# Layer norm, multi-head retention and a routed top-two mixture-of-experts MLP

A Trainium2 kernel in raw Bass, and a series of changes to it. Each change is traced through the code, then its result is given.

The kernel normalises 2048 tokens, runs a 16-head retention over eight sequences of 256 tokens, and adds the output of two experts per token. Python code fills five queues (`pe`, `act`, `dve`, `pool`, `sp`); `emit` writes each out as one engine's stream, with `wait_ge` on counted semaphores where an op lists a need, and each DMA counts 16. The first loop runs blocks b = 0 to 7; in it the generator `disp` is advanced by `next` calls and slips the routing arithmetic, which ends in the index tables `gidx` and `sidx`, between the attention steps. PSUM bank `ps[6]` is shared: columns 0:256 take `cross` and `av`, columns 256:392 are `psd`. The second loop, with the first gathers and first layers issued ahead of it and the last tile's third layer and scatter after it, takes 39 expert tiles through gather, three layers and a scatter with add, and many attention buffers lie in regions that expert weights fill later.

## The inputs

The reference program's inputs, by name, type and shape:

~~~text
L0_attn_x: float32 [8, 256, 128]
L0_attn_WQ: float32 [16, 8, 128]
L0_attn_WK: float32 [16, 8, 128]
L0_attn_WV: float32 [16, 8, 128]
L0_attn_WO: float32 [128, 128]
L0_attn_gamma: float32 [128]
L0_attn_beta: float32 [128]
L0_ffn_expert_tokens: float32 [8, 128]
L0_ffn_W1: float32 [8, 128, 512]
L0_ffn_b1: float32 [8, 512]
L0_ffn_W2: float32 [8, 512, 512]
L0_ffn_b2: float32 [8, 512]
L0_ffn_W3: float32 [8, 512, 128]
L0_ffn_b3: float32 [8, 128]
~~~

## The kernel

This version passes the check below.

~~~python
import numpy as np
import concourse.bass as bass
from concourse import mybir
F32 = mybir.dt.float32
F32R = mybir.dt.float32r
BF16 = mybir.dt.bfloat16
I32 = mybir.dt.int32
U32 = mybir.dt.uint32
ALU = mybir.AluOpType
ACT = mybir.ActivationFunctionType
AX = mybir.AxisListType
NTOK, D, HID, NEXP = 2048, 128, 512, 8
NTT = NTOK // 128
NB, SEQ, NHEAD = 8, 256, 16
NT = 39
NTP = 40
LATE = 3
C_ID, C_MASK, C_BLK, C_CEN = 0, 128, 256, 384
C_TAB = 512
C_P = 1536
C_IT = 1537
C_K = 1577
C_L = 1593
C_G = 1657
C_REP = 1661
C_N = 2173
B_IO, B_TRI, B_ONE, B_LM = 0, 128, 256, 384
B_N = 448
def constants():
    c = np.zeros((128, C_N), np.float32)
    p = np.arange(128)
    c[:, C_ID:C_ID + 128] = np.eye(128)
    c[:, C_MASK:C_MASK + 128] = p[None, :] >= p[:, None]
    same = (p[:, None] // 8) == (p[None, :] // 8)
    c[:, C_BLK:C_BLK + 128] = same
    c[:, C_CEN:C_CEN + 128] = np.eye(128) - same / 8.0
    ex = np.arange(0, 8, 2, dtype=np.float32) / np.float32(8)
    angle = np.power(np.float32(10.0), np.float32(-4.0) * ex).astype(np.float32)
    pos = np.arange(SEQ, dtype=np.float32)
    ang = (pos[None, :] * angle[(p % 8) // 2][:, None]).astype(np.float32).astype(np.float64)
    sgn = np.where(p % 2 == 0, -1.0, 1.0)[:, None]
    g = (1.0 - 2.0 ** (-5.0 - (p // 8)))[:, None]
    up, down = g ** pos[None, :], g ** -pos[None, :].astype(np.float64)
    for n, t in enumerate((np.cos(ang) * up, np.sin(ang) * sgn * up, np.cos(ang) * down, np.sin(ang) * sgn * down)):
        c[:, C_TAB + 256 * n:C_TAB + 256 * (n + 1)] = t
    c[:, C_P] = p
    c[:, C_IT:C_IT + NTP] = np.arange(NTP)
    c[:, C_K:C_K + 16] = 128 * np.arange(16)
    c[:, C_G:C_G + 4] = (p[:, None] // 32) == np.arange(4)[None, :]
    e = np.arange(8)
    c[:, C_L:C_L + 64] = (e[None, :] < e[:, None]).reshape(1, 64)
    m, part, u = p // 32, (p // 8) % 4, p % 8
    for n, use in enumerate((part < 2, part >= 2, part % 2 == 0, part % 2 == 1)):
        c[:, C_REP + 128 * n:C_REP + 128 * (n + 1)] = ((p[:, None] % 32) == (8 * m + u)[None, :]) & use[None, :]
    b = np.zeros((128, B_N), np.float32)
    b[:, B_IO:B_IO + 128] = p[None, :]
    b[:, B_TRI:B_TRI + 128] = p[:, None] < p[None, :]
    b[:, B_ONE:B_ONE + 128] = 1
    b[:, B_LM:B_LM + 64] = (e[None, :] < e[:, None]).reshape(1, 64)
    return c, b
class Queue:
    def __init__(self, sem):
        self.sem, self.n, self.ops = sem, 0, []
    def __call__(self, fn, *needs, sig=True):
        self.ops.append((fn, [x for x in needs if x is not None], sig))
        if sig:
            self.n += 1
            return (self.sem, self.n)
    def dma(self, fn, done, *needs):
        self.ops.append((fn, [x for x in needs if x is not None], done.sem))
        done.n += 16
        return (done.sem, done.n)
    def emit(self, eng):
        seen = {}
        for fn, needs, sig in self.ops:
            for sem, value in (x for n in needs for x in (n if isinstance(n, list) else [n])):
                if seen.get(sem.name, 0) < value:
                    eng.wait_ge(sem, value)
                    seen[sem.name] = value
            ins = fn()
            if sig is True:
                ins.then_inc(self.sem, 1)
            elif sig is not False:
                ins.then_inc(sig, 16)
class DmaSem:
    def __init__(self, sem):
        self.sem, self.n = sem, 0
def moe_retention_kernel(nc, x, wqkv, wvo, gb, etokT, w1, w2, w3, b1t, b23, cf, cb, out):
    def at(name, cols, dt, off, parts=128):
        return nc.alloc_sbuf_tensor_at(name, [parts, cols], dt, offset=off)
    R0 = 16512
    W2H, W2L = R0, R0 + 65536
    W1O, W3O = R0 + 131072, R0 + 147456
    B2O, B3O = R0 + 163840, R0 + 180224
    F0 = R0 + 184320
    w2h = at("w2h", 8 * 2048, F32R, W2H)
    w2l = at("w2l", 8 * 2048, F32R, W2L)
    w1s = at("w1s", 8 * 512, F32, W1O)
    w3s = at("w3s", 8 * 512, F32, W3O)
    b2s = at("b2s", 8 * 512, F32, B2O)
    b3s = at("b3s", 8 * 128, F32, B3O)
    o = F0
    ident = at("ident", 128, F32, o); o += 512
    gidx = at("gidx", NTP, U32, o); o += 160
    sidx = at("sidx", NTP, U32, o); o += 160
    ex = at("ex", NTP, F32, o); o += 160
    exi = at("exi", NTP, I32, o); o += 160
    b1s = at("b1s", 32, F32, o); o += 128
    stg = [at(f"stg{i}", 512, F32, o + 2048 * i) for i in range(4)]; o += 8192
    G0 = o
    xg = [at(f"xg{i}", 128, F32, o + p) for i, p in enumerate((1536, 512, 1024, 0))]; o += 2048
    xf = [at(f"xf{i}", 128, F32, o + 512 * i) for i in range(2)]; o += 1024
    w1c = at("w1c", 512, F32, o); o += 2048
    g1 = at("g1", 512, F32, o); o += 2048
    h1h = at("h1h", 512, F32R, o); o += 2048
    h1l = at("h1l", 512, F32R, o); o += 2048
    g2 = at("g2", 512, F32, o); o += 2048
    h2t = [at(f"h2t{i}", 512, F32, o + 2048 * i) for i in range(2)]; o += 4096
    ys = [at(f"ys{i}", 128, F32, o + 512 * i) for i in range(2)]; o += 1024
    assert o <= 229368
    o = G0
    cs = at("cs", 384, F32, o); o += 1536
    small = at("small", C_REP - C_P, F32, o); o += 512
    cbs = at("cbs", B_N, BF16, o); o += 896
    wq = at("wq", 512, F32, o); o += 2048
    et = at("et", 8, F32, o); o += 32
    mv = at("mv", 32, F32, o); o += 128
    st = at("st", 96, F32, o); o += 384
    vs = at("vs", 128, F32, o); o += 512
    qr = [at("qr0", 256, F32, o), at("qr1", 256, F32, o + 1024)]; o += 2048
    kr = [at("kr0", 256, F32, o), at("kr1", 256, F32, o + 1024)]; o += 2048
    qh = at("qh", 256, F32R, o); o += 1024
    rstd = at("rstd", 16, F32, o); o += 64
    o += 32
    wv = at("wv", 256, F32, o); o += 1024
    gbt = at("gbt", 2, F32, o); o += 32
    xr = [at(f"xr{i}", 256, F32, o + 1024 * i) for i in range(2)]; o += 2048
    rt = at("rt", 256, F32, o); o += 1024
    sq = at("sq", 256, F32, o); o += 1024
    rn = at("rn", 256, F32, o); o += 1024
    ob = at("ob", 256, F32, o); o += 1024
    vr = at("vr", 32, F32, o); o += 128
    eps = at("eps", 1, F32, o); o += 32
    nb = at("nb", 16, F32, o); o += 64
    assert o <= 229368, o
    A0 = W2H + 40960
    B0 = W2L + 40960
    C0, D0, E0 = W3O + 10240, B2O, W1O + 10240
    o = A0
    oh = [at(f"oh{i}", 128, BF16, o + 256 * i) for i in range(8)]; o += 2048
    bt = at("bt", 16 * NTP, BF16, o); o += 1280
    s1 = at("s1", 128, F32, A0)
    cm = at("cm", 128, F32, A0 + 512)
    sc = at("sc", 128, F32, A0 + 1024)
    s0 = at("s0", 128, F32, A0 + 1536)
    msk = at("msk", 128, BF16, A0 + 2048)
    ne = at("ne", 8, F32, A0 + 2304)
    ce = at("ce", 8, F32, A0 + 2336)
    be = at("be", 8, F32, A0 + 2368)
    dst = at("dst", 32, F32, A0 + 2400)
    dsi = at("dsi", 32, I32, A0 + 2528)
    dhi = at("dhi", 32, I32, A0 + 2656)
    dlo = at("dlo", 32, I32, A0 + 2784)
    dtf = at("dtf", 32, F32, o); o += 128
    dpf = at("dpf", 32, F32, o); o += 128
    tbh = at("tbh", 2 * NTP, F32, o); o += 320
    tbg = at("tbg", NTP, F32, o); o += 160
    tbe = at("tbe", NTP, F32, o - 480 - 256)
    assert o <= A0 + 4096
    xnt = at("xnt", 2048, F32, A0 + 4096)
    pt = [at(f"pt{i}", 512, F32, A0 + 12288 + 2048 * i) for i in range(6)]
    qx = at("qx", 4096, F32R, B0)
    xn = at("xn", 2048, F32, A0 + 12288)
    kst = [at(f"kst{i}", 1024, F32R, B0 + 16384 + 4096 * i) for i in range(2)]
    gt = at("gt", 1024, BF16, W1O)
    eq = at("eq", 1024, BF16, W1O + 2048)
    vm = [at(f"vm{i}", 640, F32, C0 + 2560 * i) for i in range(2)]
    kt = at("kt", 128, F32, C0 + 5120)
    smt = at("smt", 128, F32, C0 + 5632)
    tab = at("tab", 1024, F32, D0)
    tmp = at("tmp", 512, F32, E0)
    tmp2 = at("tmp2", B_N, F32, A0 + 1536)
    repf = at("repf", 512, F32, A0 + 12288 + 10240)
    repm = at("repm", 2048, F32R, D0 + 4096)
    ql = at("ql", 256, F32R, E0 + 2048)
    kh = at("kh", 256, F32R, E0 + 4096)
    kl = at("kl", 256, F32R, E0 + 5120)
    ps = [nc.alloc_psum_tensor(f"ps{i}", [128, 512], F32) for i in range(8)]
    xnd = nc.dram_tensor("xnd", (NTOK, D), F32, kind="Internal").ap()
    cmask, cblk, ccen = (cs[:, 128 * i:128 * i + 128] for i in range(3))
    pcol = small[:, C_P - C_P:C_P - C_P + 1]
    iot = small[:, C_IT - C_P:C_IT - C_P + NTP]
    grp = lambda g: small[:, C_G - C_P + g:C_G - C_P + g + 1]
    k128 = small[:, C_K - C_P:C_K - C_P + 16]
    lm8 = small[:, C_L - C_P:C_L - C_P + 64]
    b_io, b_tri, b_one = (cbs[:, 128 * i:128 * i + 128] for i in range(3))
    b_lm = cbs[:, B_LM:B_LM + 64]
    S = lambda name: nc.alloc_semaphore(name)
    pe, act, dve, pool, sp = (Queue(S(f"q_{n}")) for n in ("pe", "act", "dve", "pool", "sp"))
    d_const, d_x, d_xn = DmaSem(S("d_const")), DmaSem(S("d_x")), DmaSem(S("d_xn"))
    d_bias, d_w1, d_w3, d_b2 = DmaSem(S("d_bias")), DmaSem(S("d_w1")), DmaSem(S("d_w3")), DmaSem(S("d_b2"))
    d_xr = [DmaSem(S(f"d_xr{i}")) for i in range(2)]
    d_stg = [DmaSem(S(f"d_stg{i}")) for i in range(4)]
    d_g = [DmaSem(S(f"d_g{i}")) for i in range(4)]
    d_s = DmaSem(S("d_s"))
    V, A, G, T = nc.vector, nc.scalar, nc.gpsimd, nc.tensor
    r3 = lambda ap, a, b: ap.rearrange("p (a b) -> p a b", a=a, b=b)
    xt = x.rearrange("(t p) d -> p t d", p=128)
    xv = xn[:].rearrange("p (t d) -> p t d", d=128)
    d_x4 = [DmaSem(S(f"d_x{i}")) for i in range(4)]
    e_x = []
    for i in range(4):
        e_x.append(sp.dma(lambda i=i: nc.sync.dma_start(xv[:, 4 * i:4 * i + 4, :], xt[:, 4 * i:4 * i + 4, :]), d_x4[i]))
    d_id, d_w = DmaSem(S("d_id")), DmaSem(S("d_w"))
    for done, dst_, src_ in ((d_id, ident[:], cf[:, 0:128]), (d_w, wq[:], wqkv), (d_w, small[:], cf[:, C_P:C_REP]),
                             (d_w, repf[:], cf[:, C_REP:C_N]), (d_w, tab[:], cf[:, C_TAB:C_TAB + 1024]),
                             (d_const, et[:], etokT), (d_const, wv[:], wvo), (d_const, tmp2[:], cb),
                             (d_const, cs[:], cf[:, 128:512]), (d_const, gbt[:], gb), (d_bias, b1s[:], b1t),
                             (d_bias, b3s[:], b23[:, 4096:5120].partition_broadcast(128))):
        e = act.dma(lambda a=dst_, b=src_: nc.scalar.dma_start(a, b), done)
        if done is d_id:
            e_id = e
        elif done is d_w:
            e_w = e
        elif done is d_const:
            e_c = e
        else:
            e_b = e
    for c in range(2):
        e_vz = pool(lambda c=c: G.memset(vm[c][:], 0.0))
    e_qz = pool(lambda: G.memset(qx[:].bitcast(F32), 0.0))
    def load1(es, *needs):
        return act.dma(lambda: nc.scalar.dma_start(w1s[:].rearrange("p (e k) -> p e k", e=8)[:, es],
                                                   w1[es].rearrange("e p k -> p e k")), d_w1, *needs)
    def load3(es, *needs):
        return act.dma(lambda: nc.scalar.dma_start(
            w3s[:].rearrange("p (e c k) -> p e c k", e=8, c=4)[:, es].rearrange("p e c k -> p (e c) k"),
            w3[es].rearrange("e (c p) k -> p (e c) k", p=128)), d_w3, *needs)
    w2src = w2.rearrange("e (c p) k -> e c p k", p=128)
    pieces = []
    for e in range(8):
        for c in range(4):
            pieces.append((w2src[e, c], w2h[:, e * 2048 + c * 512:][:, 0:512], w2l[:, e * 2048 + c * 512:][:, 0:512]))
    last_lo = [None] * 4
    staged = [0]
    highs, lows = {}, {}
    EARLY = 4 * (8 - LATE)
    RING = EARLY + 4
    d_raw = [DmaSem(S(f"d_raw{i}")) for i in range(4)]
    def load(i):
        loaded.append(sp.dma(lambda: nc.sync.dma_start(stg[i % 4][:], pieces[i][0]), d_stg[i % 4], last_lo[i % 4]))
    def high_part(i, *needs, on=None):
        src, hi, lo = pieces[i]
        raw = stg[i % 4][:] if i < RING else lo.bitcast(F32)
        eng, copy = on or (act, A.copy)
        highs[i] = eng(lambda: copy(hi, raw), loaded[i], *needs)
    def low_part(i, *needs, on=None):
        src, hi, lo = pieces[i]
        raw = stg[i % 4][:] if i < RING else lo.bitcast(F32)
        eng, sub = on or (dve, V.tensor_tensor)
        lows[i] = eng(lambda: sub(lo, raw, hi, ALU.subtract), highs[i], *needs)
        if i < RING:
            last_lo[i % 4] = lows[i]
    def stage():
        i = staged[0]
        staged[0] += 1
        high_part(i)
        low_part(i, on=(pool, G.tensor_tensor))
        if i + 4 < RING:
            load(i + 4)
    def load_raw(*needs):
        for j in range(4):
            e, c = divmod(RING + 2 * j, 4)
            dst = w2l[:, e * 2048 + c * 512:][:, 0:1024].bitcast(F32)
            loaded.extend(2 * [sp.dma(lambda e=e, c=c, dst=dst: nc.sync.dma_start(
                r3(dst, 2, 512), w2src[e, c:c + 2].rearrange("c p k -> p c k")), d_raw[j], *needs)])
    loaded = []
    dve(lambda: V.memset(eps[:], 1e-5))
    mvv = mv[:].rearrange("p (t k) -> p t k", k=2)
    psd = ps[6][:, 256:392]
    e_sd, e_xn, e_xt = [], [], []
    def stats(g):
        for t in range(4 * g, 4 * g + 4):
            e = dve(lambda t=t: V.bn_stats(st[:, 6 * t:6 * t + 6], xn[:, 128 * t:128 * t + 128]), e_x[g])
        for t in range(4 * g, 4 * g + 4):
            e = dve(lambda t=t: V.bn_aggr(mv[:, 2 * t:2 * t + 2], st[:, 6 * t:6 * t + 6]), e)
        e_sd.append(act(lambda: A.activation(rstd[:, 4 * g:4 * g + 4], mvv[:, 4 * g:4 * g + 4, 1], ACT.Sqrt,
                                             bias=eps[:]), e))
    def normalise(g):
        gs = slice(4 * g, 4 * g + 4)
        e = dve(lambda: V.reciprocal(rstd[:, gs], rstd[:, gs]), e_sd[g])
        e_nb = dve(lambda: V.scalar_tensor_tensor(nb[:, gs], mvv[:, gs, 0], -1.0, rstd[:, gs], ALU.mult, ALU.mult), e)
        for t in range(4 * g, 4 * g + 4):
            c = slice(128 * t, 128 * t + 128)
            if t % 2:
                e_xn.append(act(lambda t=t, c=c: A.activation(xn[:, c], xn[:, c], ACT.Identity, bias=nb[:, t:t + 1],
                                                              scale=rstd[:, t:t + 1]), e_nb))
            else:
                e_xn.append(dve(lambda t=t, c=c: V.tensor_scalar(xn[:, c], xn[:, c], mv[:, 2 * t:2 * t + 1],
                                                                 rstd[:, t:t + 1], ALU.subtract, ALU.mult), e))
    def transpose_x(g):
        bank = ps[(3, 4, 7, 2)[g]]
        for t in range(4 * g, 4 * g + 4):
            e = pe(lambda t=t: T.transpose(bank[:, 128 * (t % 4):128 * (t % 4) + 128],
                                           xn[:, 128 * t:128 * t + 128], ident[:]), e_xn[t], e_id)
        e_xt.append(act(lambda: A.copy(xnt[:, 512 * g:512 * g + 512], bank[:]), e))
    def expert_scores(g):
        for t in range(4 * g, 4 * g + 4):
            e = pe(lambda t=t: T.matmul(psd[:, 8 * t:8 * t + 8], xnt[:, 128 * t:128 * t + 128], et[:],
                                        start=True, stop=True, skip_group_check=True), e_xt[g], e_c)
        return e
    def rep_groups(gs, eng, mul):
        for g in gs:
            e = eng(lambda g=g: mul(r3(repm[:], 4, 512)[:, :, 128 * g:128 * g + 128], r3(repf[:], 4, 128), grp(g)), e_w)
        return e
    def halve_bias():
        return pool(lambda: G.tensor_scalar(b3s[:], b3s[:], 0.5, None, ALU.mult), e_b)
    state = {}
    def dispatch():
        def step(fn, *needs):
            state["e"] = dve(fn, state.get("e"), *needs)
        scv = r3(sc[:], 16, 8)
        s_oth = scv.unsqueeze(2).to_broadcast([128, 16, 8, 8])
        s_own = scv.unsqueeze(3).to_broadcast([128, 16, 8, 8])
        four = lambda a: a.rearrange("p (t e f) -> p t e f", t=16, e=8)
        step(lambda: V.tensor_copy(sc[:], psd[:, 0:128]), e_sc)
        step(lambda: V.tensor_tensor(four(gt[:]), s_oth, s_own, ALU.is_gt))
        yield
        step(lambda: V.tensor_tensor(four(eq[:]), s_oth, s_own, ALU.is_equal))
        step(lambda: V.tensor_tensor(r3(eq[:], 16, 64), r3(eq[:], 16, 64),
                                     b_lm.unsqueeze(1).to_broadcast([128, 16, 64]), ALU.mult), e_cb)
        step(lambda: V.tensor_tensor(gt[:], gt[:], eq[:], ALU.add))
        step(lambda: V.tensor_reduce(s0[:], r3(gt[:], 128, 8), AX.X, ALU.add))
        R["gt"] = state["e"]
        step(lambda: V.tensor_scalar(msk[:], s0[:], 2.0, None, ALU.is_lt))
        yield
        e_m = state["e"]
        mv3 = r3(msk[:], 16, 8)
        pe(lambda: T.matmul(psd[:, 0:128], b_tri, msk[:], start=True, stop=False, skip_group_check=True), e_m, sig=False)
        for t in range(16):
            e_p = pe(lambda t=t: T.matmul(
                r3(psd[:, 8 * (t + 1):136], 16 - t, 8), b_one,
                mv3[:, t:t + 1, :].to_broadcast([128, 16 - t, 8]), start=False, stop=(t == 15), skip_group_check=True))
        step(lambda: V.tensor_copy(ne[:], psd[:, 128:136]), e_p)
        step(lambda: V.tensor_tensor(r3(cm[:], 8, 16), ne[:].unsqueeze(2).to_broadcast([128, 8, 16]),
                                     k128.unsqueeze(1).to_broadcast([128, 8, 16]), ALU.is_gt))
        step(lambda: V.tensor_reduce(ce[:], r3(cm[:], 8, 16), AX.X, ALU.add))
        step(lambda: V.tensor_tensor(r3(cm[:, 0:64], 8, 8), ce[:].unsqueeze(1).to_broadcast([128, 8, 8]),
                                     r3(lm8, 8, 8), ALU.mult))
        step(lambda: V.tensor_reduce(be[:], r3(cm[:, 0:64], 8, 8), AX.X, ALU.add))
        step(lambda: V.scalar_tensor_tensor(r3(s0[:], 16, 8), be[:].unsqueeze(1).to_broadcast([128, 16, 8]), 128.0,
                                            r3(psd[:, 0:128], 16, 8), ALU.mult, ALU.add))
        R["psd"] = state["e"]
        yield
        step(lambda: V.scalar_tensor_tensor(s1[:], s0[:], 1.0, msk[:], ALU.add, ALU.mult))
        step(lambda: V.tensor_reduce(dst[:, 0:16], r3(s1[:], 16, 8), AX.X, ALU.max))
        step(lambda: V.tensor_scalar(dst[:, 0:16], dst[:, 0:16], -1.0, None, ALU.add))
        step(lambda: V.scalar_tensor_tensor(s1[:], s0[:], -8192.0, msk[:], ALU.add, ALU.mult))
        step(lambda: V.tensor_reduce(dst[:, 16:32], r3(s1[:], 16, 8), AX.X, ALU.min))
        step(lambda: V.tensor_scalar(dst[:, 16:32], dst[:, 16:32], 8192.0, None, ALU.add))
        step(lambda: V.tensor_copy(dsi[:], dst[:]))
        step(lambda: V.tensor_scalar(dhi[:], dsi[:], 7, None, ALU.logical_shift_right))
        step(lambda: V.tensor_scalar(dlo[:], dsi[:], 127, None, ALU.bitwise_and))
        step(lambda: V.tensor_copy(dtf[:], dhi[:]))
        step(lambda: V.tensor_copy(dpf[:], dlo[:]))
        yield
        step(lambda: V.memset(ex[:], 0.0))
        for e_ in range(1, 8):
            step(lambda e_=e_: V.scalar_tensor_tensor(ex[:], iot, be[:, e_:e_ + 1], ex[:], ALU.is_ge, ALU.add))
        step(lambda: V.tensor_copy(exi[:], ex[:]))
        yield
        yield
        e0, used = state["e"], None
        bt3 = bt[:].rearrange("p (i k c) -> p i k c", i=8, k=2)
        for j in range(4):
            i8 = slice(8 * j, 8 * j + 8)
            for i in range(8 * j + 4, 8 * j + 8):
                e_oh = pool(lambda i=i: G.tensor_scalar(oh[i % 8][:], b_io, dpf[:, i:i + 1], None, ALU.is_equal),
                            used, e0)
            yield
            t1 = iot[:, 8 * (j % 2) + 1:8 * (j % 2) + 9]
            e = dve(lambda i8=i8: V.tensor_tensor(bt3[:, :, 1, :], iot.unsqueeze(1).to_broadcast([128, 8, NTP]),
                                                  dtf[:, i8].unsqueeze(2).to_broadcast([128, 8, NTP]), ALU.is_equal),
                    e0, used)
            dve(lambda t1=t1: V.tensor_tensor(bt3[:, :, 0, :], bt3[:, :, 1, :],
                                              t1.unsqueeze(2).to_broadcast([128, 8, NTP]), ALU.mult), e)
            e = dve(lambda: V.tensor_scalar(bt3[:, :, 1, :], bt3[:, :, 1, :], pcol, None, ALU.mult), e)
            for i in range(8 * j, 8 * j + 4):
                e = dve(lambda i=i: V.tensor_scalar(oh[i % 8][:], b_io, dpf[:, i:i + 1], None, ALU.is_equal), used)
            yield
            for i in range(8 * j, 8 * j + 8):
                used = pe(lambda i=i: T.matmul(r3(psd[:, 0:2 * NTP], 2, NTP), oh[i % 8][:], bt3[:, i % 8],
                                               start=(i % 8 == 0), stop=(i % 8 == 7),
                                               skip_group_check=True), e, e_oh, R.get("rt"))
            if j == 0:
                R["psd"] = dve(lambda: V.tensor_copy(tbh[:], psd[:, 0:2 * NTP]), used)
            else:
                R["psd"] = dve(lambda: V.tensor_tensor(tbh[:], tbh[:], psd[:, 0:2 * NTP], ALU.add), used, R["psd"])
            yield
        state["e"] = R["psd"]
        step(lambda: V.tensor_scalar(tbg[:], tbh[:, 0:NTP], -1.0, 0.0, ALU.add, ALU.max))
        step(lambda: V.scalar_tensor_tensor(tbg[:], tbg[:], 128.0, tbh[:, NTP:2 * NTP], ALU.mult, ALU.add))
        step(lambda: V.tensor_copy(gidx[:], tbg[:]))
        step(lambda: V.tensor_scalar(tbe[:], tbh[:, 0:NTP], 0.0, 4096.0, ALU.is_equal, ALU.mult))
        step(lambda: V.tensor_tensor(tbe[:], tbe[:], tbg[:], ALU.add))
        step(lambda: V.tensor_copy(sidx[:], tbe[:]))
        yield
    disp = dispatch()
    ov = out.rearrange("(b c p) d -> b p c d", p=128, c=2)
    xrv = x.rearrange("(b c p) d -> b p c d", p=128, c=2)
    mm = lambda o_, l, r, s=True, p=True: T.matmul(o_, l, r, start=s, stop=p, skip_group_check=True)
    R = {}
    d_ob = DmaSem(S("d_ob"))
    tabv = {0: tab[:, 0:512], 1: tab[:, 512:1024]}
    def proj(b, n):
        xs = xnt[:, 256 * b:256 * b + 256]
        for k in range(2):
            R["proj", n, b] = pe(lambda k=k: mm(ps[n][:, 256 * k:256 * k + 256], wq[:, 256 * n + 128 * k:256 * n + 128 * k + 128], xs),
                   R.get(("qx", 0, b - 1)) if n == 0 else R.get(("kst", 0, b - 1)), e_xt[b // 2], e_w)
    def rotate(b, n):
        dstb = (qr, kr)[n][b % 2]
        hi, lo = ((qh, ql), (kh, kl))[n]
        e = dve(lambda: V.tensor_tensor(tmp[:], ps[n][:], tabv[n], ALU.mult), R["proj", n, b], e_w, R.get("tmp"))
        R["tmp"] = R["rot", n, b] = dve(lambda: V.tensor_tensor(dstb[:], tmp[:, 0:256], tmp[:, 256:512], ALU.add), e,
                                        R.get(("cross", b - 2)), R.get(("kt", b - 2)))
        e = act(lambda: A.copy(hi[:], dstb[:]), R["tmp"], R.get(("rep", n, b - 1)))
        R["lo", n, b] = pool(lambda: G.tensor_tensor(lo[:], dstb[:], hi[:], ALU.subtract), e, R.get(("rep", n, b - 1)))
    def stack(b, n):
        hi, lo = ((qh, ql), (kh, kl))[n]
        bank = ((ps[0], ps[5]), (ps[1], ps[0]))[n]
        free = (R["kst", 1, b], R.get(("qx", 1, b - 1))) if n == 0 else (R["rot", 1, b], R["rot", 0, b])
        for g in range(4):
            cols = slice(256 * (g // 2), 256 * (g // 2) + 256)
            for k, (src, s_) in enumerate(((hi, True), (lo, False))):
                w = repm[:, 1024 * n + 512 * k + 128 * g:1024 * n + 512 * k + 128 * g + 128]
                e = pe(lambda g=g, src=src, s_=s_, w=w, cols=cols: mm(bank[g % 2][:, cols], w, src[:], s_, not s_),
                       R["lo", n, b], free[g % 2], e_rep)
            R["rep", n, g, b] = R["rep", n, b] = e
    def unstack_k(b):
        for i, bank, eng, copy in ((0, ps[1], act, A.copy), (1, ps[0], dve, V.tensor_copy)):
            R["kst", i, b] = eng(lambda i=i, bank=bank, copy=copy: copy(
                kst[b % 2][:].rearrange("p (j i c) -> p j i c", j=2, i=2)[:, :, i, :], r3(bank[:], 2, 256)),
                                 R["rep", 1, 2 + i, b], R.get(("sc", b - 2)))
    def unstack_q(b, i):
        qv = qx[:].rearrange("p (j i m c) -> p j i m c", j=2, i=2, m=4)
        R["qx", i, b] = []
        for eng, copy, ms in ((act, A.copy, (0, 1)), (dve, V.tensor_copy, (2, 3))):
            for m in ms:
                rows = slice(32 * m, 32 * m + 32)
                e = eng(lambda m=m, rows=rows, copy=copy: copy(
                    qv[rows, :, i, m, :], r3(ps[(0, 5)[i]][rows, :], 2, 256)),
                    R["rep", 0, 2 + i, b], R.get(("sc", b - 1)), e_qz)
            R["qx", i, b].append(e)
    def projv(b):
        for c in range(2):
            R["v", b] = pe(lambda c=c: mm(ps[2][:, 128 * c:128 * c + 128],
                                          xnt[:, 256 * b + 128 * c:256 * b + 128 * c + 128], wv[:, 0:128]),
                           R.get(("smt", b - 1)), R.get(("vm", b - 1)), e_xt[3], e_c)
    def unpackv(b):
        for c in range(2):
            R["vm", b] = act(lambda c=c: A.copy(
                vm[c][:].rearrange("p (g m u) -> p g m u", g=4, m=4)[:, :, :, 0:8],
                ps[2][:, 128 * c:128 * c + 128].rearrange("p (g m u) -> p g m u", g=4, m=4)),
                R["v", b], R.get(("av", b - 1)), e_vz)
        R["vs", b] = act(lambda: A.copy(vs[:], ps[2][:, 0:128]), R["v", b], R.get(("s", b - 1)))
    def ktrans(b):
        e = pe(lambda: T.transpose(ps[2][:, 256:384], kr[b % 2][:, 0:128], ident[:]), R["rot", 1, b], R["vs", b])
        R["kt", b] = act(lambda: A.copy(kt[:], ps[2][:, 256:384]), e, R.get(("s", b - 1)))
    def smat(b):
        R["s", b] = pe(lambda: mm(ps[2][:, 384:512], kt[:], vs[:]), R["kt", b])
        R["smt", b] = dve(lambda: V.tensor_tensor(smt[:], ps[2][:, 384:512], cblk, ALU.mult), R["s", b],
                          R.get(("cross", b - 1)))
    def score(b, i):
        c, g = divmod(i, 4)
        n = 8 * b + i
        bank, p = 3 + n % 2, pt[n % 6]
        qv = qx[:].rearrange("p (g m c i) -> p g m c i", g=4, m=4, c=2)
        R["sc", b] = pe(lambda: mm(r3(ps[bank][:], 4, 128), kst[b % 2][:, 256 * g + 128 * c:256 * g + 128 * c + 128],
                                   qv[:, g, :, c, :]),
                        R["qx", g % 2, b], R["kst", g % 2, b], R.get(("evac", n - 2)), e_xt[n % 2])
        if i in (1, 2, 7):
            e = R["evac", n] = act(lambda: A.copy(p[:], ps[bank][:]), R["sc", b], R.get(("avn", n - 6)), e_rep, e_st, e_c)
            R["p", n] = pool(lambda: G.affine_select(out=r3(p[:], 4, 128), in_=r3(p[:], 4, 128),
                                                     compare_op=ALU.is_ge, fill=0.0, base=0,
                                                     pattern=[[0, 4], [1, 128]], channel_multiplier=-1), e)
        else:
            R["p", n] = R["evac", n] = dve(lambda: V.tensor_tensor(
                r3(p[:], 4, 128), r3(ps[bank][:], 4, 128), cmask.unsqueeze(1).to_broadcast([128, 4, 128]), ALU.mult),
                R["sc", b], R.get(("avn", n - 6)), e_rep, e_st, e_c)
    def cross(b):
        R["cross", b] = pe(lambda: mm(ps[6][:, 128:256], smt[:], qr[b % 2][:, 128:256], True, False), R["smt", b],
                           R.get(("rt", b - 1)), R.get("psd"))
    def av(b, c):
        for m in range(4):
            for g in range(4):
                n = 8 * b + 4 * c + g
                e = pe(lambda m=m, g=g, n=n: mm(ps[6][32 * g:32 * g + 32, 128 * c:128 * c + 128],
                                                vm[c][:, 160 * g + 32 * m:160 * g + 32 * m + 32],
                                                pt[n % 6][:, 128 * m:128 * m + 128], c == 0 and m == 0, m == 3),
                       R["p", n], R["vm", b], R.get(("rt", b - 1)), R.get("psd"))
                R["avn", n] = R["av", b] = e
    def evac(b):
        R["rt"] = R["rt", b] = act(lambda: A.copy(rt[:], ps[6][:, 0:256]), R["av", b], R.get(("cen", b - 1)))
    def centre(b):
        for c in range(2):
            e = pe(lambda c=c: mm(ps[7][:, 128 * c:128 * c + 128], rt[:, 128 * c:128 * c + 128], ccen),
                   R["rt", b], R.get(("base", b - 1)))
        R["cen", b] = e
        e = act(lambda: A.activation(sq[:], ps[7][:, 0:256], ACT.Square), e, R.get(("y", b - 1)))
        e = dve(lambda: V.tensor_reduce(vr[:], r3(sq[:], 32, 8), AX.X, ALU.add), e, R.get(("rn", b - 1)))
        R["sd", b] = act(lambda: A.activation(vr[:], vr[:], ACT.Sqrt, bias=eps[:], scale=0.125), e)
    def norm(b):
        e = dve(lambda: V.reciprocal(vr[:], vr[:]), R["sd", b])
        R["rn", b] = dve(lambda: V.tensor_tensor(r3(rn[:], 32, 8), r3(ps[7][:, 0:256], 32, 8),
                                                 vr[:].unsqueeze(2).to_broadcast([128, 32, 8]), ALU.mult), e,
                         R.get(("back", b - 1)))
    def back(b):
        for c in range(2):
            R["back", b] = pe(lambda c=c: T.transpose(ps[7][:, 256 + 128 * c:384 + 128 * c],
                                                      rn[:, 128 * c:128 * c + 128], ident[:]),
                              R["rn", b], R.get(("an", b - 1)))
        R["an", b] = act(lambda: A.activation(sq[:], ps[7][:, 256:512], ACT.Identity, bias=gbt[:, 1:2],
                                              scale=gbt[:, 0:1]), R["back", b])
    def load_x(b):
        R["xr", b] = sp.dma(lambda: nc.sync.dma_start(xr[b % 2][:].rearrange("p (c d) -> p c d", c=2), xrv[b]),
                            d_xr[b % 2], R.get(("base", b - 2)))
    def wout(b):
        for c in range(2):
            R["y", b] = pe(lambda c=c: mm(ps[7][:, 128 * c:128 * c + 128], sq[:, 128 * c:128 * c + 128],
                                          wv[:, 128:256]), R["an", b])
        R["base", b] = dve(lambda: V.tensor_tensor(ob[:], ps[7][:, 0:256], xr[b % 2][:], ALU.add), R["y", b], R["xr", b],
                           R.get(("ost", b - 1)))
        if b + 2 < NB:
            load_x(b + 2)
        R["ost", b] = sp.dma(lambda: nc.sync.dma_start(ov[b], ob[:].rearrange("p (c d) -> p c d", c=2)),
                             d_ob, R["base", b])
    X = {}
    regs, vregs, ready = {}, {}, {}
    def gather(t, *needs):
        X["g", t] = pool.dma(lambda: nc.gpsimd.indirect_dma_start(
            xg[t % 4][:], None, xnd, bass.IndirectOffsetOnAxis(ap=gidx[:, t:t + 1], axis=0)),
            d_g[t % 4], X.get(("xT", t - 4)), state["e"], e_st, *needs)
    def xtrans(t, *needs):
        X["xT", t] = pe(lambda: T.transpose(ps[5][:, 0:128], xg[t % 4][:], ident[:]), X["g", t], X.get(("x", t - 1)), *needs)
        X["x", t] = act(lambda: A.copy(xf[t % 2][:], ps[5][:, 0:128]), X["xT", t], X.get(("L1", t - 2)))
    def loadreg(t):
        regs[t] = nc.tensor.value_load(exi[0:1, t:t + 1], min_val=0, max_val=7)
    def fetch(t, *needs):
        def copy():
            vregs[t] = nc.vector.value_load(exi[0:1, t:t + 1], min_val=0, max_val=7)
            return V.tensor_copy(w1c[:], w1s[:, bass.ds(vregs[t] * 512, 512)])
        X["w1", t] = dve(copy, X.get(("L1", t - 1)), ready["w1"], state["e"], *needs)
    def layer1(t, *needs):
        def piece(c):
            if c == 0 and t < 2:
                loadreg(t)
            return mm(ps[0][:, 128 * c:128 * c + 128], w1c[:, 128 * c:128 * c + 128], xf[t % 2][:])
        for c in range(4):
            X["L1", t] = pe(lambda c=c: piece(c), X["x", t], X.get(("b1", t - 1)), X["w1", t])
    def bias1(t, *needs):
        X["b1", t] = dve(lambda: V.tensor_tensor(
            r3(g1[:], 4, 128), r3(ps[0][:], 4, 128),
            b1s[:, bass.ds(vregs[t] * 4, 4)].unsqueeze(2).to_broadcast([128, 4, 128]), ALU.add),
            X["L1", t], X.get(("h1l", t - 1)), e_b, *needs)
        if t + 1 < NT:
            fetch(t + 1)
    def gelu1(t):
        X["g1", t] = act(lambda: A.activation(g1[:], g1[:], ACT.Gelu), X["b1", t])
    def high(t):
        X["h1h", t] = act(lambda: A.copy(h1h[:], g1[:]), X["g1", t], X.get(("L2", t - 1)))
    def low(t):
        X["h1l", t] = dve(lambda: V.tensor_tensor(h1l[:], g1[:], h1h[:], ALU.subtract), X["h1h", t], X.get(("L2", t - 1)))
    stats(0)
    stats(1)
    e_rep = [rep_groups((0, 1), pool, lambda o_, i_, m: G.tensor_scalar(o_, i_, m, None, ALU.mult)),
             rep_groups((2, 3), act, lambda o_, i_, m: A.activation(o_, i_, ACT.Identity, scale=m))]
    normalise(0)
    transpose_x(0)
    proj(0, 1)
    stats(2)
    normalise(1)
    transpose_x(1)
    rotate(0, 1)
    proj(0, 0)
    stats(3)
    normalise(2)
    transpose_x(2)
    rotate(0, 0)
    normalise(3)
    e_st = sp.dma(lambda: nc.sync.dma_start(xnd.rearrange("(t p) d -> p t d", p=128), xv), d_xn, *e_xn)
    load_x(0)
    load_x(1)
    for i in range(4):
        load(i)
    transpose_x(3)
    stack(0, 1)
    unstack_k(0)
    expert_scores(0)
    expert_scores(1)
    stack(0, 0)
    unstack_q(0, 0)
    unstack_q(0, 1)
    e_cb = dve(lambda: V.tensor_copy(cbs[:], tmp2[:]), e_c)
    expert_scores(2)
    e_sc = expert_scores(3)
    projv(0)
    unpackv(0)
    next(disp)
    for b in range(NB):
        more = b + 1 < NB
        if b == NB - 2:
            gather(0)
        score(b, 0)
        if more:
            proj(b + 1, 1)
            rotate(b + 1, 1)
        score(b, 1)
        if b:
            centre(b - 1)
        ktrans(b)
        score(b, 2)
        if more:
            proj(b + 1, 0)
        score(b, 3)
        if more:
            rotate(b + 1, 0)
        smat(b)
        if b:
            norm(b - 1)
        if not more:
            gather(1, R["smt", b])
            for i in (20, 21):
                high_part(i, R["v", b], state["e"])
        if staged[0] < EARLY:
            stage()
        score(b, 4)
        next(disp, None)
        av(b, 0)
        if more:
            stack(b + 1, 1)
            unstack_k(b + 1)
        else:
            xtrans(0, R["qx", 1, b])
            fetch(0, R["kt", b], *R["qx", 0, b])
            for i in (22, 23):
                high_part(i, R["v", b], state["e"])
        score(b, 5)
        next(disp, None)
        if staged[0] < EARLY:
            stage()
        if b:
            back(b - 1)
        score(b, 6)
        if not more:
            layer1(0)
            bias1(0, R["kt", b], R["s", b])
        cross(b)
        score(b, 7)
        next(disp, None)
        if more:
            stack(b + 1, 0)
            unstack_q(b + 1, 0)
            unstack_q(b + 1, 1)
            projv(b + 1)
        if b == NB - 2:
            ready["w1"] = load1(slice(8 - LATE, 8), R["rep", 0, b + 1], R["rot", 0, b + 1])
            e_b2 = act.dma(lambda: nc.scalar.dma_start(b2s[:], b23[:, 0:4096].partition_broadcast(128)), d_b2,
                           R["rep", 0, b + 1], R["rot", 0, b + 1])
        if not more:
            load_raw(R["sc", b])
            low_part(20, R["sc", b])
            gather(3, R["p", 8 * b + 6])
        if b:
            wout(b - 1)
        if not more:
            low_part(21)
        av(b, 1)
        if not more:
            e_w3b = load3(slice(8 - LATE, 8), R["av", b], R["cross", b], R["s", b])
        evac(b)
        if more:
            unpackv(b + 1)
        if staged[0] < EARLY:
            stage()
        if b == 0:
            load1(slice(0, 8 - LATE), R["gt"])
            load3(slice(0, 8 - LATE))
            e_b3 = halve_bias()
    assert next(disp, None) is None
    def layer2(t):
        bank = ps[2]
        def rhs(w, c):
            return w[:, bass.ds(regs[t] * 2048 + 512 * c, 512)]
        for c in range(4):
            cc = slice(128 * c, 128 * c + 128)
            pe(lambda c=c, cc=cc: mm(bank[:], h1h[:, cc], rhs(w2l, c), c == 0, False), X["h1l", t],
               X.get(("b2", t - 1)), *ready["w2"], sig=False)
            pe(lambda c=c, cc=cc: mm(bank[:], h1l[:, cc], rhs(w2h, c), False, False), sig=False)
            X["L2", t] = pe(lambda c=c, cc=cc: mm(bank[:], h1h[:, cc], rhs(w2h, c), False, c == 3))
            if c == 1 and t + 2 < NT:
                pe(lambda: loadreg(t + 2), sig=False)
        if t + 1 < NT:
            high(t + 1)
        X["b2", t] = dve(lambda: V.tensor_tensor(g2[:], bank[:], b2s[:, bass.ds(vregs[t] * 512, 512)], ALU.add),
                         X["L2", t], X.get(("T2", t - 1)), *ready["end"])
        X["g2", t] = act(lambda: A.activation(g2[:], g2[:], ACT.Gelu), X["b2", t])
        if t + 1 < NT:
            low(t + 1)
    def trans2(t):
        for c in range(4):
            X["T2", t] = pe(lambda c=c: T.transpose(ps[3][:, 128 * c:128 * c + 128], g2[:, 128 * c:128 * c + 128],
                                                    ident[:]), X["g2", t], X.get(("h2", t - 1)))
        X["h2", t] = act(lambda: A.copy(h2t[t % 2][:], ps[3][:]), X["T2", t], X.get(("L3", t - 2)))
    def layer3(t):
        bank = ps[4][:, 0:128]
        def rhs(c):
            return w3s[:, bass.ds(regs[t] * 512 + 128 * c, 128)]
        for c in range(4):
            X["L3", t] = pe(lambda c=c: mm(bank, h2t[t % 2][:, 128 * c:128 * c + 128], rhs(c), c == 0, c == 3),
                            X["h2", t], X.get(("ys", t - 1)), e_w3b)
        X["ys", t] = dve(lambda: V.scalar_tensor_tensor(ys[t % 2][:], bank, 0.5, b3s[:, bass.ds(vregs[t] * 128, 128)],
                                                        ALU.mult, ALU.add), X["L3", t], X.get(("add", t - 2)), e_b3)
    def scatter(t):
        X["add", t] = pool.dma(lambda: nc.gpsimd.indirect_dma_start(
            out, bass.IndirectOffsetOnAxis(ap=sidx[:, t:t + 1], axis=0), ys[t % 2][:], None,
            bounds_check=NTOK - 1, oob_is_err=False, compute_op=ALU.add),
            d_s, X["ys", t], X.get(("add", t - 1)), R["ost", NB - 1])
    centre(NB - 1)
    gather(2, R["cen", NB - 1])
    xtrans(1)
    low_part(22)
    layer1(1)
    after = [R["av", NB - 1], R["v", NB - 1]]
    on_pool = (pool, G.tensor_copy), (pool, G.tensor_tensor)
    for i in (25, 28):
        high_part(i, *after, on=on_pool[0])
        low_part(i, on=on_pool[1])
    high_part(24, *after)
    norm(NB - 1)
    gelu1(0)
    low_part(23)
    high(0)
    back(NB - 1)
    low_part(24)
    low(0)
    bias1(1)
    high_part(26, *after)
    low_part(26)
    wout(NB - 1)
    for i in (27, 29):
        high_part(i, *after)
        low_part(i)
    gelu1(1)
    for i in (30, 31):
        high_part(i, *after)
        low_part(i)
    xtrans(2)
    ready["w2"] = list(lows.values())
    ready["end"] = [e_b2, R["ost", NB - 1], R["base", NB - 1], R["y", NB - 1]]
    for t in range(NT):
        if t + 4 < NT:
            gather(t + 4)
        layer2(t)
        if t + 3 < NT:
            xtrans(t + 3)
        if t:
            layer3(t - 1)
            scatter(t - 1)
        if t + 2 < NT:
            layer1(t + 2)
            bias1(t + 2)
            gelu1(t + 2)
        trans2(t)
    layer3(NT - 1)
    scatter(NT - 1)
    pool.ops.append((lambda: None, [X["add", NT - 1]], False))
    with nc.Block() as block:
        @block.sync
        def _(eng):
            sp.emit(eng)
        @block.scalar
        def _(eng):
            act.emit(eng)
        @block.vector
        def _(eng):
            dve.emit(eng)
        @block.gpsimd
        def _(eng):
            pool.emit(eng)
        @block.tensor
        def _(eng):
            pe.emit(eng)
def kernel(**inputs):
    import concourse.bacc as bacc
    from concourse.bass_utils import run_bass_kernel_spmd
    a = {k: np.asarray(v) for k, v in inputs.items()}
    swap = np.arange(128) ^ 1
    wqT = a["L0_attn_WQ"].reshape(128, 128).T
    wkT = a["L0_attn_WK"].reshape(128, 128).T
    wvT = a["L0_attn_WV"].reshape(128, 128).T
    cf, cb = constants()
    arrays = {
        "x": a["L0_attn_x"].reshape(NTOK, D),
        "wqkv": np.concatenate([wqT, wqT[:, swap], wkT, wkT[:, swap]], axis=1),
        "wvo": np.concatenate([wvT, a["L0_attn_WO"]], axis=1),
        "gb": np.stack([a["L0_attn_gamma"], a["L0_attn_beta"]], axis=1),
        "etokT": a["L0_ffn_expert_tokens"].T,
        "w1": a["L0_ffn_W1"], "w2": a["L0_ffn_W2"], "w3": a["L0_ffn_W3"],
        "b1t": a["L0_ffn_b1"].reshape(8, 4, 128).transpose(2, 0, 1).reshape(128, 32),
        "b23": np.concatenate([a["L0_ffn_b2"].reshape(1, 4096), a["L0_ffn_b3"].reshape(1, 1024)], axis=1),
        "cf": cf, "cb": cb,
    }
    arrays = {k: np.ascontiguousarray(v) for k, v in arrays.items()}
    nc = bacc.Bacc("TRN2", target_bir_lowering=False, num_devices=1)
    aps = {k: nc.dram_tensor(f"in_{k}", v.shape, mybir.dt.from_np(v.dtype), kind="ExternalInput").ap()
           for k, v in arrays.items()}
    out = nc.dram_tensor("out_0", (NTOK, D), F32, kind="ExternalOutput").ap()
    moe_retention_kernel(nc, *aps.values(), out)
    r = run_bass_kernel_spmd(nc, [{f"in_{k}": v for k, v in arrays.items()}], core_ids=[0])
    return r.results[0]["out_0"].reshape(8, 256, 128)
~~~

## The check

Each version is built for the chip and then run in the instruction-level simulator with its race detector on. The run must end, and the outputs must be finite and agree with the reference within bounds. A version can fail by a data race (a PSUM bank conflict among them), a semaphore race, a deadlock, NaN or inf, wrong values, a read of memory that it has not written, or a refusal by the build. The simulator fills memory that was never written with NaN and refuses most reads of bytes that still belong to an earlier tile.

## Change 1, to the kernel above

~~~diff
--- before.py
+++ after.py
@@ -211,21 +211,19 @@
     e_x = []
     for i in range(4):
         e_x.append(sp.dma(lambda i=i: nc.sync.dma_start(xv[:, 4 * i:4 * i + 4, :], xt[:, 4 * i:4 * i + 4, :]), d_x4[i]))
-    d_id, d_w = DmaSem(S("d_id")), DmaSem(S("d_w"))
-    for done, dst_, src_ in ((d_id, ident[:], cf[:, 0:128]), (d_w, wq[:], wqkv), (d_w, small[:], cf[:, C_P:C_REP]),
-                             (d_w, repf[:], cf[:, C_REP:C_N]), (d_w, tab[:], cf[:, C_TAB:C_TAB + 1024]),
-                             (d_const, et[:], etokT), (d_const, wv[:], wvo), (d_const, tmp2[:], cb),
-                             (d_const, cs[:], cf[:, 128:512]), (d_const, gbt[:], gb), (d_bias, b1s[:], b1t),
-                             (d_bias, b3s[:], b23[:, 4096:5120].partition_broadcast(128))):
-        e = act.dma(lambda a=dst_, b=src_: nc.scalar.dma_start(a, b), done)
-        if done is d_id:
-            e_id = e
-        elif done is d_w:
-            e_w = e
-        elif done is d_const:
-            e_c = e
-        else:
-            e_b = e
+    d_rep, d_id, d_w = DmaSem(S("d_rep")), DmaSem(S("d_id")), DmaSem(S("d_w"))
+    on_act = lambda done, dst_, src_: act.dma(lambda: nc.scalar.dma_start(dst_, src_), done)
+    on_sp = lambda done, dst_, src_: sp.dma(lambda: nc.sync.dma_start(dst_, src_), done)
+    on_act(d_rep, small[:], cf[:, C_P:C_REP])
+    e_r = on_act(d_rep, repf[:], cf[:, C_REP:C_N])
+    e_id = on_act(d_id, ident[:], cf[:, 0:128])
+    on_act(d_w, wq[:], wqkv)
+    e_w = on_act(d_w, tab[:], cf[:, C_TAB:C_TAB + 1024])
+    for dst_, src_ in ((et[:], etokT), (wv[:], wvo), (tmp2[:], cb), (cs[:], cf[:, 128:512])):
+        on_sp(d_const, dst_, src_)
+    e_c = on_sp(d_const, gbt[:], gb)
+    on_sp(d_bias, b1s[:], b1t)
+    e_b = on_sp(d_bias, b3s[:], b23[:, 4096:5120].partition_broadcast(128))
     for c in range(2):
         e_vz = pool(lambda c=c: G.memset(vm[c][:], 0.0))
     e_qz = pool(lambda: G.memset(qx[:].bitcast(F32), 0.0))
@@ -311,7 +309,7 @@
         return e
     def rep_groups(gs, eng, mul):
         for g in gs:
-            e = eng(lambda g=g: mul(r3(repm[:], 4, 512)[:, :, 128 * g:128 * g + 128], r3(repf[:], 4, 128), grp(g)), e_w)
+            e = eng(lambda g=g: mul(r3(repm[:], 4, 512)[:, :, 128 * g:128 * g + 128], r3(repf[:], 4, 128), grp(g)), e_r)
         return e
     def halve_bias():
         return pool(lambda: G.tensor_scalar(b3s[:], b3s[:], 0.5, None, ALU.mult), e_b)
@@ -329,6 +327,7 @@
         step(lambda: V.tensor_tensor(four(eq[:]), s_oth, s_own, ALU.is_equal))
         step(lambda: V.tensor_tensor(r3(eq[:], 16, 64), r3(eq[:], 16, 64),
                                      b_lm.unsqueeze(1).to_broadcast([128, 16, 64]), ALU.mult), e_cb)
+        yield
         step(lambda: V.tensor_tensor(gt[:], gt[:], eq[:], ALU.add))
         step(lambda: V.tensor_reduce(s0[:], r3(gt[:], 128, 8), AX.X, ALU.add))
         R["gt"] = state["e"]
@@ -582,10 +581,12 @@
     transpose_x(1)
     rotate(0, 1)
     proj(0, 0)
+    expert_scores(0)
     stats(3)
     normalise(2)
     transpose_x(2)
     rotate(0, 0)
+    expert_scores(1)
     normalise(3)
     e_st = sp.dma(lambda: nc.sync.dma_start(xnd.rearrange("(t p) d -> p t d", p=128), xv), d_xn, *e_xn)
     load_x(0)
@@ -595,13 +596,11 @@
     transpose_x(3)
     stack(0, 1)
     unstack_k(0)
-    expert_scores(0)
-    expert_scores(1)
+    expert_scores(2)
     stack(0, 0)
     unstack_q(0, 0)
     unstack_q(0, 1)
     e_cb = dve(lambda: V.tensor_copy(cbs[:], tmp2[:]), e_c)
-    expert_scores(2)
     e_sc = expert_scores(3)
     projv(0)
     unpackv(0)
@@ -615,6 +614,8 @@
             proj(b + 1, 1)
             rotate(b + 1, 1)
         score(b, 1)
+        if b == 0:
+            next(disp)
         if b:
             centre(b - 1)
         ktrans(b)
~~~

The constant loads are split between the act and sp queues with a new semaphore d_rep, expert_scores calls move earlier, and dispatch gains one yield, matched by one extra next(disp) in block 0. Two things are to be checked: whether every reader of small, repf and the moved constants is ordered after its load, and whether no start=True matmul on psd falls between cross(b) and av(b, 1) in ps[6].

`small` and `repf` each add 16 to `d_rep`, so `e_r` is 32 and `rep_groups` waits for both. `lm8`, `k128`, `iot` and `pcol` are read on dve from the segment with `ne` on; dve has by then run the multiply of `score(0, 0)`, which needs `e_rep`, so it follows both loads. On sp, `d_const` takes five loads and `e_c` is 80; `expert_scores`, `projv`, `e_cb` and `score` list it, which covers pe, dve and act before `ccen`, `cblk` and `gbt` are read. `e_b` is 32 for two loads, and `bias1` and `halve_bias` list it. `e_w` keeps `wq` and `tab`. Every reader is ordered.

`dispatch` has 20 yields, met by 1 + 1 + 18 calls before block 6. The `b_tri` matmul is in segment 4, the call after `score(0, 5)`. The `j` starts are segments 10, 13, 16 and 19, the calls after `score(b, 5)` in blocks 2 to 5. Each stands after `av(b, 0)` and before `cross(b)`. All `expert_scores` precede block 0, and `gidx` is written in segment 20, before `gather(0)`.

Verdict: it passes the check.

Result: the version passed the check.

## Change 2, to the kernel above

~~~diff
--- before.py
+++ after.py
@@ -440,7 +440,7 @@
         for i, bank, eng, copy in ((0, ps[1], act, A.copy), (1, ps[0], dve, V.tensor_copy)):
             R["kst", i, b] = eng(lambda i=i, bank=bank, copy=copy: copy(
                 kst[b % 2][:].rearrange("p (j i c) -> p j i c", j=2, i=2)[:, :, i, :], r3(bank[:], 2, 256)),
-                                 R["rep", 1, 2 + i, b], R.get(("sc", b - 2)))
+                                 R["rep", 1, 2 + i, b], R.get(("sc", b - 2)), R.get("gt"))
     def unstack_q(b, i):
         qv = qx[:].rearrange("p (j i m c) -> p j i m c", j=2, i=2, m=4)
         R["qx", i, b] = []
@@ -455,7 +455,7 @@
         for c in range(2):
             R["v", b] = pe(lambda c=c: mm(ps[2][:, 128 * c:128 * c + 128],
                                           xnt[:, 256 * b + 128 * c:256 * b + 128 * c + 128], wv[:, 0:128]),
-                           R.get(("smt", b - 1)), R.get(("vm", b - 1)), e_xt[3], e_c)
+                           R.get(("smt", b - 1)), R.get(("vm", b - 1)))
     def unpackv(b):
         for c in range(2):
             R["vm", b] = act(lambda c=c: A.copy(
@@ -477,9 +477,9 @@
         qv = qx[:].rearrange("p (g m c i) -> p g m c i", g=4, m=4, c=2)
         R["sc", b] = pe(lambda: mm(r3(ps[bank][:], 4, 128), kst[b % 2][:, 256 * g + 128 * c:256 * g + 128 * c + 128],
                                    qv[:, g, :, c, :]),
-                        R["qx", g % 2, b], R["kst", g % 2, b], R.get(("evac", n - 2)), e_xt[n % 2])
+                        R["qx", g % 2, b], R["kst", g % 2, b], R.get(("evac", n - 2)))
         if i in (1, 2, 7):
-            e = R["evac", n] = act(lambda: A.copy(p[:], ps[bank][:]), R["sc", b], R.get(("avn", n - 6)), e_rep, e_st, e_c)
+            e = R["evac", n] = act(lambda: A.copy(p[:], ps[bank][:]), R["sc", b], R.get(("avn", n - 6)), e_rep)
             R["p", n] = pool(lambda: G.affine_select(out=r3(p[:], 4, 128), in_=r3(p[:], 4, 128),
                                                      compare_op=ALU.is_ge, fill=0.0, base=0,
                                                      pattern=[[0, 4], [1, 128]], channel_multiplier=-1), e)
~~~

The change adds R["gt"] to the waits in unstack_k and drops e_xt and e_c from projv, e_xt from the matmul in score, and e_st and e_c from its act copy. Two things are to be checked: whether the act writes of pt[1] and pt[2] stay ordered after the e_st DMA's read of xn, and whether the pe queue has already waited for e_xt and e_c before projv and score.

`xn` starts at `A0 + 12288`, as `pt[0]` does, and its 8192 bytes span `pt[0]` to `pt[3]`. The dve multiply of `score(0, 0)` still needs `e_st` and `e_c`. `rotate(1, 1)` comes next; its add is a later dve count, and act's `A.copy(hi[:], dstb[:])` waits for it through `R["tmp"]`. That act copy stands before the act copy of `score(0, 1)`. VectorE's queue is strict FIFO, as the Trainium skill's PSUM page states, so the add's count puts both waits in the past. The writes of `pt[1]` and `pt[2]` follow the DMA's read.

On pe, `expert_scores(0)` and `expert_scores(1)` waited for `e_xt[0]` and `e_xt[1]`, the act reads of banks 3 and 4. `expert_scores(3)`, directly before `projv(0)`, waited for `e_xt[3]` and `e_c`. The dropped needs repeat waits already made.

The added `R.get("gt")` is `None` for `unstack_k(0)`. Before `unstack_k(1)` is issued, the call after `score(0, 4)` has queued that reduce on dve, behind work that needs no later copy.

Verdict: it passes the check.

Result: the version passed the check.

## Change 3, to the kernel above

~~~diff
--- before.py
+++ after.py
@@ -327,13 +327,14 @@
         step(lambda: V.tensor_tensor(four(gt[:]), s_oth, s_own, ALU.is_gt))
         yield
         step(lambda: V.tensor_tensor(four(eq[:]), s_oth, s_own, ALU.is_equal))
+        yield
         step(lambda: V.tensor_tensor(r3(eq[:], 16, 64), r3(eq[:], 16, 64),
                                      b_lm.unsqueeze(1).to_broadcast([128, 16, 64]), ALU.mult), e_cb)
         step(lambda: V.tensor_tensor(gt[:], gt[:], eq[:], ALU.add))
+        yield
         step(lambda: V.tensor_reduce(s0[:], r3(gt[:], 128, 8), AX.X, ALU.add))
         R["gt"] = state["e"]
         step(lambda: V.tensor_scalar(msk[:], s0[:], 2.0, None, ALU.is_lt))
-        yield
         e_m = state["e"]
         mv3 = r3(msk[:], 16, 8)
         pe(lambda: T.matmul(psd[:, 0:128], b_tri, msk[:], start=True, stop=False, skip_group_check=True), e_m, sig=False)
~~~

The change adds two yields among the early steps of dispatch and removes the one after msk, leaving the next(disp) calls as they are. Two things are to be checked: whether each start=True matmul on psd is issued outside the span from cross(b) to av(b, 1) in ps[6], and whether dispatch has issued its write of gidx by the time gather(0) takes state["e"].

`dispatch` had 19 yields and now has 20. The `b_tri` matmul, with `start=True`, moves to segment 4, the call after `score(0, 7)`. The starts of the `j` loop move to segments 10, 13, 16 and 19, the last calls of blocks 2 to 5. All five stand after `cross(b)` and before `av(b, 1)`, which adds with `start` false. The Trainium skill's PSUM page says such a start clears the written-bits of the whole bank, so `av(b, 1)` overwrites what `cross(b)` left. This is a fault, but it raises nothing while the kernel runs and shows only in the final comparison.

The calls before block 6 number 1 + 6 × 3 = 19. `V.tensor_copy(gidx[:], tbg[:])` is in segment 20, run after `score(6, 4)`. `gather(0)` opens block 6, and `state["e"]` there is still the copy to `exi` from block 1, since the loop over `j` does not update it. The gather waits for that count and `e_st` only, while the write of `gidx` is queued on dve behind block 6's first scores. The gather reads `gidx[:, 0:1]` unwritten, during the run.

Verdict: it reads memory that it has not written, or goes out of bounds.

Result: the version read memory that it had not written, or went out of bounds.

~~~text
RuntimeError: Attempt to read data for sbuf tensor gidx_56 (id: 13) accessed memory that's uninitialized
~~~

## Change 4, on top of change 1

~~~diff
--- before.py
+++ after.py
@@ -325,14 +325,14 @@
         step(lambda: V.tensor_tensor(four(gt[:]), s_oth, s_own, ALU.is_gt))
         yield
         step(lambda: V.tensor_tensor(four(eq[:]), s_oth, s_own, ALU.is_equal))
+        yield
         step(lambda: V.tensor_tensor(r3(eq[:], 16, 64), r3(eq[:], 16, 64),
                                      b_lm.unsqueeze(1).to_broadcast([128, 16, 64]), ALU.mult), e_cb)
+        step(lambda: V.tensor_tensor(gt[:], gt[:], eq[:], ALU.add))
         yield
-        step(lambda: V.tensor_tensor(gt[:], gt[:], eq[:], ALU.add))
         step(lambda: V.tensor_reduce(s0[:], r3(gt[:], 128, 8), AX.X, ALU.add))
         R["gt"] = state["e"]
         step(lambda: V.tensor_scalar(msk[:], s0[:], 2.0, None, ALU.is_lt))
-        yield
         e_m = state["e"]
         mv3 = r3(msk[:], 16, 8)
         pe(lambda: T.matmul(psd[:, 0:128], b_tri, msk[:], start=True, stop=False, skip_group_check=True), e_m, sig=False)
@@ -340,6 +340,7 @@
             e_p = pe(lambda t=t: T.matmul(
                 r3(psd[:, 8 * (t + 1):136], 16 - t, 8), b_one,
                 mv3[:, t:t + 1, :].to_broadcast([128, 16 - t, 8]), start=False, stop=(t == 15), skip_group_check=True))
+        yield
         step(lambda: V.tensor_copy(ne[:], psd[:, 128:136]), e_p)
         step(lambda: V.tensor_tensor(r3(cm[:], 8, 16), ne[:].unsqueeze(2).to_broadcast([128, 8, 16]),
                                      k128.unsqueeze(1).to_broadcast([128, 8, 16]), ALU.is_gt))
~~~

The change rearranges the yields in the first half of dispatch and adds one between the psd matmuls and the copy to ne; the next(disp) calls stay. Two things are to be checked: whether state["e"] covers the write of gidx when gather(0) is issued, and whether every start=True matmul on psd stays clear of the accumulation that cross(b) opens and av(b, 1) closes in ps[6].

`dispatch` now has 21 yields, and the calls before block 6 number 1 + 4 + 5 × 3 = 20. `gidx` is written in segment 21, after `score(6, 4)`, while `gather(0)` opens block 6 with `state["e"]` still at the copy to `exi`. That place is broken, in block 6.

The `b_tri` start is in segment 4, after `score(0, 5)` and ahead of `cross(0)`. The `j` starts fall in segments 11, 14, 17 and 20, the last calls of blocks 2 to 5, between `cross(b)` and `av(b, 1)`. Those clear the bits of an open sum.

Block 0 fails before either. Segment 4 ends after `e_p`, and `V.tensor_copy(ne[:], psd[:, 128:136])` is issued only after `score(0, 7)`. In between pe gets `cross(0)`, whose `R.get("psd")` is still `None`, because segment 5 sets it. The copy waits for `e_p`, and dve has followed pe only through `score(0, 6)`, by its multiply. So `cross(0)` writes `ps[6]` and the copy reads `ps[6]` on the same partitions, with no order between them.

Verdict: it fails with a data race.

Result: the version failed with a data race.

~~~text
PsumBankConflict: PSUM bank conflict (core 0): DVE READ(ps6) and the earlier PE WRITE(ps6) both use PSUM bank 6, partitions 0-31, and nothing orders them: the earlier instruction is PE instruction #109 and engine DVE is only synchronized with PE instructions through #108. Two engines may not access one 2048-byte PSUM bank within the same 32-partition quadrant at the same time, reads included and whether or not their bytes overlap (here partitions 0-127 on PE and 0-127 on DVE): the bank is one single-ported RAM per partition and the hardware does not arbitrate. On trn2 the NEFF runs to completion and NRT reports TRAINIUM_NC_ERROR_TYPE_PSUM_COLLISION (NRT_EXEC_COMPLETED_WITH_ERR, code 1004), a colliding read can return corrupted data and a colliding Activation or DVE write is mostly dropped; measured for every pairing of a PE write, an Activation read or write and a DVE read or write in one block, clean across quadrants and across banks. Order the two with a semaphore wait, or put them on different banks. (neuron-cc's scheduler fences such pairs, in a pass concourse does not run; Tile serializes the accesses to each PSUM bank.)
[cut]
~~~

## Change 5, on top of change 1

~~~diff
--- before.py
+++ after.py
@@ -604,7 +604,6 @@
     e_sc = expert_scores(3)
     projv(0)
     unpackv(0)
-    next(disp)
     for b in range(NB):
         more = b + 1 < NB
         if b == NB - 2:
@@ -613,9 +612,10 @@
         if more:
             proj(b + 1, 1)
             rotate(b + 1, 1)
-        score(b, 1)
         if b == 0:
             next(disp)
+            next(disp)
+        score(b, 1)
         if b:
             centre(b - 1)
         ktrans(b)
~~~

The change moves the first two next(disp) calls to a single place in block 0, after rotate(1, 1) and before score(0, 1). Two things are to be checked: whether the copy of psd into sc is complete before later matmuls overwrite psd in ps[6], and whether the later dispatch segments keep their places relative to cross(b), av(b, 1) and gather(0).

`V.tensor_copy(sc[:], psd[:, 0:128])` reads `ps[6]`, columns 256:384. On dve it now stands behind the multiply of `score(0, 0)` and both ops of `rotate(1, 1)`. The next writer of the bank is the first matmul of `av(0, 0)`, with `pt[0]` and `vm[0]`. It needs `R["p", 0]`, that same multiply, and `R["vm", 0]` from act; `R.get(("rt", b - 1))` and `R.get("psd")` are `None`. Earlier on pe, `score(0, 3)` and `score(0, 4)` wait for act copies, and act had by then followed dve only through the add of `rotate(1, 1)`. The act copy for `rotate(1, 0)` comes after those. No wait on pe up to that first matmul reaches the `sc` copy. The read spans all partitions and the write takes partitions 0 to 31; the Trainium skill's PSUM page makes this a collision even on disjoint columns.

Two calls still precede the one after `score(0, 4)`, so segments 3 to 20 keep their places against `cross(b)`, `av(b, 1)` and `gather(0)`. That place holds, but the unordered pair is met in block 0.

Verdict: it fails with a data race.

Result: the version failed with a data race.

~~~text
PsumBankConflict: PSUM bank conflict (core 0): PE WRITE(ps6) and the earlier DVE READ(ps6) both use PSUM bank 6, partitions 0-31, and nothing orders them: the earlier instruction is DVE instruction #63 and engine PE is only synchronized with DVE instructions through #62. Two engines may not access one 2048-byte PSUM bank within the same 32-partition quadrant at the same time, reads included and whether or not their bytes overlap (here partitions 0-127 on DVE and 0-31 on PE): the bank is one single-ported RAM per partition and the hardware does not arbitrate. On trn2 the NEFF runs to completion and NRT reports TRAINIUM_NC_ERROR_TYPE_PSUM_COLLISION (NRT_EXEC_COMPLETED_WITH_ERR, code 1004), a colliding read can return corrupted data and a colliding Activation or DVE write is mostly dropped; measured for every pairing of a PE write, an Activation read or write and a DVE read or write in one block, clean across quadrants and across banks. Order the two with a semaphore wait, or put them on different banks. (neuron-cc's scheduler fences such pairs, in a pass concourse does not run; Tile serializes the accesses to each PSUM bank.)
[cut]
~~~

## Change 6, to the kernel above

~~~diff
--- before.py
+++ after.py
@@ -368,7 +368,6 @@
         for e_ in range(1, 8):
             step(lambda e_=e_: V.scalar_tensor_tensor(ex[:], iot, be[:, e_:e_ + 1], ex[:], ALU.is_ge, ALU.add))
         step(lambda: V.tensor_copy(exi[:], ex[:]))
-        yield
         yield
         e0, used = state["e"], None
         bt3 = bt[:].rearrange("p (i k c) -> p i k c", i=8, k=2)
~~~

The change removes one of the two consecutive yields after the copy to exi in dispatch, so each later segment runs one next(disp) call earlier. Two things are to be checked: whether the start=True matmuls into psd, at their new places, meet no open accumulation of cross or av in ps[6], and whether the oh and bt writes still follow the last reads of the buffers they alias at A0.

`dispatch` now has 18 yields. The `b_tri` matmul stays in segment 3, after `score(0, 5)` and before `cross(0)`. The `j` starts move to segments 8, 11, 14 and 17, the first calls of blocks 2 to 5, after `score(b, 4)` and before `av(b, 0)`. There the sum of block b - 1 was closed by `av(b - 1, 1)`, and the matmuls need `R.get("rt")`, the `evac(b - 1)` that read it out. `av(b, 0)` opens the next sum with `start` true and waits for `R["psd"]`, the dve read of `psd`. No sum is open at any of the four starts.

`oh` and `bt` cover `A0` to `A0 + 3328`, over `s1`, `cm`, `sc`, `s0`, `msk`, `be` and the others. Every reader on dve is a link in the `step` chain, or the `e_cb` copy out of `tmp2` that the chain waits for, and the pe reads of `msk` end before `ne` is copied. `e0` is the chain's end, the copy to `exi`. The pool writes and the `bt` write list `e0`, and the dve `oh` writes follow `bt` in their queue. `gidx` is written in segment 18, in block 5, before `gather(0)`.

Verdict: it passes the check.

Result: the version passed the check.
